# A change to a kernel

A Trainium2 kernel in raw Bass. Each change is traced through the code before it is run; then its result is given, and at the end why.

## The inputs

From the reference program:

~~~python
kernel_name = 'mk_adaln_attn_ffn_d2_seqx_r4_ca2e54'
~~~

The reference program's inputs, by name, type and shape:

~~~text
x: float32 [16, 256, 256]
fside_BxSxS_0: float32 [16, 256, 256]
itok_B_0_5: int32 [16]
itok_B_0_63: int32 [16]
condB_zX: float32 [16]
condB_zY: float32 [16]
condB_zR: float32 [16]
itok_B_0_15: int32 [16]
L0_cond_braak_embed: float32 [6, 256]
L0_attn_w_qkv: float32 [768, 256]
L0_attn_b_qkv: float32 [768]
L0_attn_w_out: float32 [256, 256]
L0_attn_b_out: float32 [256]
L0_cond2_W: float32 [64, 256, 256]
L0_cond2_b: float32 [64, 256]
L0_ffn_w_gate: float32 [704, 256]
L0_ffn_w_up: float32 [704, 256]
L0_ffn_w_down: float32 [256, 704]
L1_attn_g_norm: float32 [256]
L1_attn_W_qkv: float32 [256, 3072]
L1_attn_W_out: float32 [1024, 256]
L1_attn_pm: float32 [2, 16, 16, 64]
L1_cond2_fc1_w: float32 [1024, 256]
L1_cond2_fc1_b: float32 [1024]
L1_cond2_fc2_w: float32 [192, 1024]
L1_cond2_fc2_b: float32 [192]
L1_cond2_experts_w: float32 [16, 64, 1024]
L1_cond2_experts_b: float32 [16, 64]
L1_ffn_w_router: float32 [8, 256]
L1_ffn_W1: float32 [8, 1024, 256]
L1_ffn_b1: float32 [8, 1024]
L1_ffn_W2: float32 [8, 256, 1024]
L1_ffn_b2: float32 [8, 256]
L1_ffn_Ws1: float32 [1024, 256]
L1_ffn_bs1: float32 [1024]
L1_ffn_Ws2: float32 [256, 1024]
L1_ffn_bs2: float32 [256]
~~~

## The kernel

This version passes the check below. Parts that the changes do not touch are left out, as marked.

~~~python
from contextlib import ExitStack
import numpy as np
import concourse.bass as bass
from concourse import mybir
F32 = mybir.dt.float32
BF16 = mybir.dt.bfloat16
F32R = mybir.dt.float32r
U32 = mybir.dt.uint32
I32 = mybir.dt.int32
ALU = mybir.AluOpType
ACT = mybir.ActivationFunctionType
AX = mybir.AxisListType
B = 16
TOK = 4096
FFN = 704
# ... lines 16 to 20 left out
EPS = float(np.finfo(np.float32).eps)
class Steps:
    def __init__(self, sem):
        self.sem, self.n = sem, 0
    def up(self):
        self.n += 1
        return self.sem, 1
# ... lines 28 to 39 left out
        inst = e.matmul(out, l, r, start=k == 0, stop=k == len(pairs) - 1)
# ... lines 41 to 45 left out
def program(nc, a, out):
    ctx = ExitStack()
    with ctx:
        def sem(name):
            return ctx.enter_context(nc.semaphore(name))
        stage = []
        def tile(name, *shape, dt=F32):
            n = int(np.prod(shape))
            return folded(stage[0].enter_context(nc.sbuf_tensor(name, [128, n], dt))[:, :], shape)
# ... lines 55 to 65 left out
        banks = [ctx.enter_context(nc.psum_tensor(f"bank{i}", [128, 512], F32)) for i in range(8)]
# ... lines 67 to 80 left out
        s_const, l_ids = sem("s_const"), sem("l_ids")
        l_x = [sem(f"l_x{i}") for i in range(2)]
        s_v, s_a, s_p = sem("vector_step"), sem("scalar_step"), sem("gpsimd_step")
        vs, ac, po = Steps(s_v), Steps(s_a), Steps(s_p)
# ... lines 85 to 127 left out
        xn, ex = [xe[:, 0:FFN], xe[:, FFN:2 * FFN]], [xe[:, 2 * FFN:3 * FFN], xe[:, 3 * FFN:4 * FFN]]
# ... lines 129 to 132 left out
        l_wa, l_in, l_wc, l_bc, l_rw = sem("l_wa"), sem("l_in"), sem("l_wcat"), sem("l_bcat"), sem("l_rot")
        l_R = [sem(f"l_R{i}") for i in range(2)]
        l_wb = [sem(f"l_wb{i}") for i in range(2)]
        p_S, p_T, p_PV = sem("p_scores"), sem("p_turned"), sem("p_values")
        p_rsT, p_bc, p_wo, p_s0, p_p0, p_pv0, p_qk, p_v = (sem(f"p_{n}") for n in (
            "rsT", "bc", "wo0", "s0", "p0", "pv0", "qk0", "v0"))
        p_cat, p_txq, p_gu, p_th, p_dn, p_wt = (sem(f"p_{n}") for n in ("cat", "txq", "gu", "th", "dn", "wt"))
        v_mx, v_ri, v_on, v_xa, v_m0, v_n0, v_xlo, v_rq, v_V = (sem(f"v_{n}") for n in (
            "max", "ri", "on0", "xattn", "m0", "n0", "xlo", "rotread", "V0"))
        v_c2, v_st, v_xqlo, v_g, v_mul, v_hlo, v_xf, v_wlo = (sem(f"v_{n}") for n in (
            "c2", "steps", "xqlo", "gated", "mul", "hlo", "xffn", "wlo"))
        c_P, c_PT, c_rsT, c_bc, c_e0, c_pt0, c_x1, c_xq, c_th, c_h, c_wh = (sem(f"c_{n}") for n in (
            "P", "PT", "rsT", "bc", "e0", "pt0", "x1", "xq", "tanh", "hhi", "whi"))
        g_V, g_tq, g_rot, g_q = sem("g_V"), sem("g_tq"), sem("g_rot"), sem("g_quant")
# ... lines 147 to 369 left out
            def up(b, st, c):
                if not 0 <= b < B:
                    return
                k4 = 4 * b + 2 * st
                if c:
                    e.wait_ge(v_g, k4 + 1)
                elif st:
                    e.wait_ge(v_mul, k4)
                elif b + 3 < B:
                    e.wait_ge(c_e0, b + 4)
                else:
                    e.wait_ge(v_V, B)
                i = ((7, 5), (5, 6))[st][c]
                matmuls3(e, banks[i][:, 0:352], [
                    (cut(xqT, lambda x: x[:, k, st * 128:st * 128 + 128]),
                     cut(wuT, lambda x: x[:, k, c * 352:c * 352 + 352])) for k in range(2)]).then_inc(p_gu, 1)
# ... lines 386 to 471 left out
        def act_ab(e):
            def exps(P):
                if not 0 <= P < 8 * B:
                    return
                b, p = divmod(P, 8)
                mx, rs = mx0[b % 2], rs0[b % 2]
                if p == 0 and b >= 2:
                    e.wait_ge(p_rsT, b - 1)
                for g in range(2):
                    n = 2 * p + g
                    bank, dst = banks[2 * (P % 2) + g], Ph[P % 2][g]
                    e.wait_ge(v_mx, 2 * P + g + 1)
                    if P >= 2:
                        e.wait_ge(p_T, 2 * (P - 2) + g + 1)
                    e.activation(dst[:, 0, :], bank[:, 0:128], ACT.Exp, bias=mx[:, 0, n:n + 1], scale=1.0,
                                 accum_out=rs[:, 0, n:n + 1])
                    e.activation(dst[:, 1:3, :], bank[:, 128:384].rearrange("p (a n) -> p a n", a=2), ACT.Exp,
                                 bias=mx[:, 1, n:n + 1], scale=1.0, accum_out=rs[:, 1, n:n + 1]).then_inc(c_P, 1)
# ... lines 490 to 577 left out
            for b in range(-2, B + 2):
                for p in range(8):
# ... lines 580 to 582 left out
                    exps(P + 1)
# ... lines 584 to 603 left out
        def dve_ab(e):
# ... lines 605 to 622 left out
            def normal_out(b):
# ... lines 624 to 627 left out
                e.tensor_tensor(OT0, halves(4), OT0, ALU.mult).then_inc(v_on, 1)
            def add_attention(b):
# ... lines 630 to 632 left out
                for d in range(2):
                    inst = e.scalar_tensor_tensor(out=X[:, b, d, :], in0=halves(7)[:, d, :], scalar=b_out0[:, d:d + 1],
                                                  in1=X[:, b, d, :], op0=ALU.add, op1=ALU.add)
# ... lines 636 to 641 left out
            def first_norm(b):
# ... lines 643 to 649 left out
                e.tensor_scalar(P0[:, 0, :], P0[:, 0, :], st0[:, 4:5], None, ALU.mult)
                e.tensor_scalar(P0[:, 1, :], P0[:, 1, :], st0[:, 5:6], None, ALU.mult).then_inc(v_n0, 1)
# ... lines 652 to 656 left out
            def rotate(b, qk):
# ... lines 658 to 663 left out
                for eo in range(2):
                    inst = e.scalar_tensor_tensor(out=rt0[qk][:, eo, :, :], in0=pqk[:, eo:eo + 1, :].broadcast_to((128, 2, 256)),
                                                  scalar=b_qk0[:, 2 * qk + eo:2 * qk + eo + 1], in1=rot0[:, eo:eo + 2, :],
                                                  op0=ALU.add, op1=ALU.mult)
                inst.then_inc(v_rq, 1)
            def add_v(b):
# ... lines 670 to 676 left out
                for sub in range(2):
                    pv, bv = (x.rearrange("p (g s c d) -> p g s c d", g=4, s=2, c=4)[:, :, sub] for x in (
                        banks[7][:, :], b_v0.rearrange("p s n -> p (s n)")))
                    inst = e.tensor_tensor(Vp[b % 2][:, :, 4 * sub:4 * sub + 4, 16 * sub:16 * sub + 16], pv, bv, ALU.add)
                inst.then_inc(v_V, 1)
            def add_category(b):
# ... lines 683 to 687 left out
                e.tensor_tensor(c2.rearrange("p (s n) -> p s n", s=2), halves(5), bv, ALU.add).then_inc(v_c2, 1)
            def scales(i, P, W, src):
# ... lines 690 to 696 left out
                e.tensor_scalar(m, m, 1.0 / 6.0, 1e-12, ALU.mult, ALU.max).then_inc(*vs.up())
# ... lines 698 to 700 left out
                e.tensor_scalar(rs, rs, 1.0 - 2.0 ** -23, None, ALU.mult).then_inc(*vs.up())
            def steps(i, P, W, src):
                nb = W // 16
                r3 = qr[i % 2][0:P, 0:nb].rearrange("p (n o) -> p n o", o=1).broadcast_to((P, nb, 16))
                x, s = xn[i % 2][0:P, 0:W], ex[i % 2][0:P, 0:W]
                e.wait_ge(s_v, vs.n)
                e.tensor_tensor(x.rearrange("p (n k) -> p n k", k=16), src.rearrange("p (n k) -> p n k", k=16), r3,
                                ALU.mult).then_inc(*vs.up())
# ... lines 709 to 711 left out
                e.tensor_scalar(s, s, 1.0, MAGIC, ALU.max, ALU.mult).then_inc(v_st, 1)
# ... lines 713 to 723 left out
            def gated(b, st, c):
# ... lines 725 to 727 left out
                e.scalar_tensor_tensor(out=sg[c], in0=sg[c], scalar=1.0, in1=banks[5 + st + c][:, 0:352],
                                       op0=ALU.add, op1=ALU.mult).then_inc(v_g, 1)
            def multiply(b, st, c):
# ... lines 731 to 736 left out
                e.scalar_tensor_tensor(out=hb[st][:, c * 352:c * 352 + 352], in0=sg[c], scalar=0.5,
                                       in1=banks[i][:, 0:352], op0=ALU.mult, op1=ALU.mult).then_inc(v_mul, 1)
# ... lines 739 to 758 left out
            def add_ffn(b):
# ... lines 760 to 762 left out
                e.tensor_tensor(X[:, b], halves(6), X[:, b], ALU.add).then_inc(v_xf, 1)
# ... lines 764 to 789 left out
            for cols, scale in ((slice(0, 256), 0.25), (slice(256, 768), 1.0)):
                inst = e.scalar_tensor_tensor(out=w_qkv0[1][:, :, cols], in0=raw0[:, :, cols], scalar=scale,
                                              in1=w_qkv0[0][:, :, cols].bitcast(F32), op0=ALU.mult, op1=ALU.subtract)
            inst.then_inc(v_wlo, 1)
            e.tensor_scalar(b_qk0[:, 0:2], b_qk0[:, 0:2], 0.25, None, ALU.mult).then_inc(*vs.up())
# ... lines 795 to 843 left out
        def pool_ab(e):
            def first_query(b):
# ... lines 846 to 853 left out
                e.tensor_tensor(q0, X[:, b], bias, ALU.add).then_inc(g_tq, 1)
                e.wait_ge(g_tq, b + 1)
            def combine(b, qk):
# ... lines 857 to 863 left out
                e.wait_ge(s_p, po.n)
                e.tensor_tensor(QK0[:, 2 * qk + 1, :], rt[:, 0, 1, :], rt[:, 1, 1, :], ALU.add).then_inc(g_rot, 1)
                e.wait_ge(g_rot, 2 * b + qk + 1)
            def rounded(i, P, W):
                nb = W // 16
                x, s = xn[i % 2][0:P, 0:W], ex[i % 2][0:P, 0:W]
                m3 = qm[i % 2][0:P, 0:nb].rearrange("p (n o) -> p n o", o=1).broadcast_to((P, nb, 16))
                e.wait_ge(v_st, i + 1)
                e.tensor_tensor(x, x, s, ALU.add).then_inc(*po.up())
                e.wait_ge(s_p, po.n)
                e.tensor_tensor(x, x, s, ALU.subtract).then_inc(*po.up())
                e.wait_ge(s_p, po.n)
                f, k = divmod(i - NB, 3)
                if 0 < i <= NB:
                    e.wait_ge(p_wt, i)
                elif i > NB and k == 0:
                    e.wait_ge(p_th, 4 * f)
                elif i > NB and k == 1:
                    e.wait_ge(p_txq, f + 1)
                elif i > NB and k == 2:
                    e.wait_ge(p_th, 4 * f + 2)
                e.tensor_tensor(hq[0:P, 0:W].rearrange("p (n k) -> p n k", k=16),
                                x.rearrange("p (n k) -> p n k", k=16), m3, ALU.mult).then_inc(g_q, 1)
                e.wait_ge(g_q, i + 1)
            set_constants(e)
            e.wait_ge(s_const, 1)
            for i in range(2):
                e.memset(Vp[i], 0.0).then_inc(g_V, 1)
                e.wait_ge(g_V, i + 1)
            first_query(0)
            for n in range(8):
                rounded(n, *blocks[n][0].shape)
            for b in range(-1, B + 2):
                for p in range(8):
                    n = 8 * (b + 2) + p
                    if b == -1 and n < NB:
                        rounded(n, *blocks[n][0].shape)
                    if p == 0 and 0 <= b - 2 < B:
                        rounded(quant_of(b - 2, 1), 128, FFN)
                    if p == 1:
                        combine(b + 1, 0)
                        if 0 <= b - 2 < B:
                            rounded(quant_of(b - 2, 2), 128, FFN)
                    if p == 2:
                        combine(b + 1, 1)
                    if p == 3:
                        first_query(b + 2)
                    if p == 4 and 0 <= b - 1 < B:
                        rounded(quant_of(b - 1, 0), 128, 512)
        next_stage()
        w1, wo1, lap = pair("w1", 2, 3072), tile("wo1", 8, 256), tile("lap", 2, 256)
        gn, zs, pmv, eps1 = tile("gn", 2), tile("zs", 4, 16), tile("pmv", 8, 128), tile("eps1", 1)
        rot1 = tile("rot1", 3, 256)
        later = tile("later", 6144)
        raw1 = folded(later, (2, 3072))
        Q1 = [tile("Q1", 4, 2, 256), folded(later[:, 0:2048], (4, 2, 256))]
        V1 = [tile("V1", 2, 1024), folded(later[:, 2048:4096], (2, 1024))]
# ... lines 921 to 927 stand in the diff
        mx1, rs1 = [tile(f"mx1{i}", 4) for i in range(2)], [tile(f"rs1{i}", 4) for i in range(2)]
        l_c, l_co, l_pm = sem("l_c"), sem("l_co"), [sem(f"l_pm{i}") for i in range(2)]
# ... lines 930 to 937 stand in the diff
        proj_bank = (6, 7, 7, 6, 6, 7, 6, 7)
        def sync_c(e):
            e.wait_ge(v_xf, B)
            for dst, src in ((lap, "lap"), (gn, "gn")):
                e.dma_start(dst, a[src]).then_inc(l_c, 16)
            for i, src in enumerate(("zX", "zY", "zR")):
                e.dma_start(zs[:, i, :], a[src].broadcast_to((128, B))).then_inc(l_c, 16)
            for c in range(6):
                e.dma_start(raw1[:, :, 512 * c:512 * c + 512], a["w1"][:, :, 512 * c:512 * c + 512]).then_inc(l_w1[c // 2], 16)
            for dst, src in ((rot1, "rot1k"), (pmv[0:64], "pmv"), (wo1, "wo1")):
                e.dma_start(dst, a[src]).then_inc(l_co, 16)
            for i in range(2):
                e.dma_start(K1[i][:, :, 0:16], a["pmk"]).then_inc(l_pm[i], 16)
        def pe_c(e):
            def scores(t):
                if not 0 <= t < 8 * B:
                    return
                b, s = divmod(t, 8)
                j, par = s // 2, b % 2
                bank = [banks[2 * (t % 2) + g] for g in range(2)]
                if t >= 2:
                    e.wait_ge(c_PT1, 2 * t - 2)
                    e.wait_ge(v_PT1, t - 1)
                for g in range(2):
                    e.matmul(bank[g][:, 0:288].rearrange("p (o n) -> p o n", o=2), identb, mask(144), start=True, stop=False)
                if s == 0 and b < 2:
                    e.wait_ge(l_pm[b], 16)
                if s % 2 == 0:
                    e.wait_ge(g_r1, 8 * b + 2 * j + 2)
                for sg in range(2):
                    for eo in range(2):
                        for g in range(2):
                            at = 64 * (s % 2) + 32 * g
                            inst = e.matmul(bank[g][:, 144 * sg:144 * sg + 144],
                                            Q1[par][at:at + 32, j, eo, 128 * sg:128 * sg + 128],
                                            K1[par][at:at + 32, 4 * j + 2 * eo + sg, :], start=False, stop=sg == 1 and eo == 1)
                inst.then_inc(p_S1, 1)
            def turn_heads(t):
                if not 0 <= t < 8 * B:
                    return
                P = P1[t % 2]
                bank = [banks[2 * (t % 2) + g] for g in range(2)]
                e.wait_ge(g_n1, t + 1)
                outs = [(bank[0][:, 128 * sg:128 * sg + 128], P[:, 2 * sg, 16:144]) for sg in range(2)]
                outs.append((bank[0][0:64, 256:384], Pm1[t % 2]))
                turn(e, outs).then_inc(p_T1, 1)
                turn(e, [(bank[1][:, 128 * sg:128 * sg + 128], P[:, 2 * sg + 1, 16:144]) for sg in range(2)]
                     ).then_inc(p_T1, 1)
            def values(t):
                if not 0 <= t < 8 * B:
                    return
                b, s = divmod(t, 8)
                at = slice(128 * (s % 4), 128 * (s % 4) + 128)
                e.wait_ge(c_PT1, 2 * t + 2)
                e.wait_ge(v_PT1, t + 1)
                if s == 0:
                    e.wait_ge(c_V1, 4 * b + 4)
                if s % 4 == 0 and t:
                    e.wait_ge(c_O1, t // 4)
                    e.wait_ge(v_O1, t // 4)
                if t == 0:
                    e.wait_ge(l_co, 48)
                for sg in range(2):
                    e.matmul(banks[4 + sg][:, at], pmv[32 * sg:32 * sg + 32, s, :], PmT1[t % 2][32 * sg:32 * sg + 32, :],
                             start=True, stop=False)
                for sg in range(2):
                    for g in range(2):
                        h = 2 * s + g
                        inst = e.matmul(banks[4 + sg][64 * g:64 * g + 64, at], V1[b % 2][:, sg, 64 * h:64 * h + 64],
                                        PT1[t % 2][:, g, sg, :], start=False, stop=True)
                inst.then_inc(p_PV1, 1)
            def project(b, n):
                if not 0 <= b < B:
                    return
                j, qk = divmod(n, 2)
                if n == 0:
                    e.wait_ge(v_xrlo, b + 1)
                    if b:
                        e.wait_ge(c_V1, 4 * b - 1)
                elif n == 1:
                    if b:
                        e.wait_ge(c_V1, 4 * b)
                elif n == 2:
                    e.wait_ge(v_x1r, 8 * b + 2)
                elif n == 3:
                    if b + 1 < B:
                        e.wait_ge(v_t7, b + 2)
                    else:
# ... lines 1026 to 1032 stand in the diff
                    if b >= 2:
                        e.wait_ge(v_back, b - 1)
                    else:
                        e.wait_ge(v_x1r, 8 * b + 3)
                else:
                    e.wait_ge(v_x1r, 8 * b + n - 1)
                if b == 0:
                    e.wait_ge(v_w1, 2 * qk + 2)
                for eo in range(2):
                    c = qk * 1024 + eo * 512 + j * 128
                    inst = matmuls3(e, halves(proj_bank[n])[:, eo, :], [
                        (cut(w1, lambda x: x[:, k, c:c + 128]), cut(xr[b % 2], lambda x: x[:, k, :])) for k in range(2)])
                inst.then_inc(p_qk1, 1)
            def project_v(b, sg, c):
                if not 0 <= b < B:
                    return
                if b == 0:
                    e.wait_ge(v_w1, 6)
                if sg == 0:
                    e.wait_ge(v_x1r, 8 * b + 7 + c)
                else:
                    e.wait_ge(c_V1, 4 * b + c + 1)
                sl = slice(sg * 128, sg * 128 + 128)
                matmuls3(e, banks[6 + c][:, :], [
                    (cut(xr[b % 2], lambda x: x[:, k, sl]),
                     cut(w1, lambda x: x[:, k, 2048 + c * 512:2048 + c * 512 + 512])) for k in range(2)]
                ).then_inc(p_V1, 1)
            def back(b, d):
                if not 0 <= b < B:
                    return
                if d == 0:
                    e.wait_ge(c_O1, 2 * b + 2)
                    e.wait_ge(v_O1, 2 * b + 2)
                    if b + 2 < B:
                        e.wait_ge(v_x1r, 8 * (b + 2) + 3)
                    elif b:
                        e.wait_ge(v_back, b)
                matmuls(e, halves(7)[:, d, :], [(wo1[:, f, d * 128:d * 128 + 128], OT1[:, f, :])
                                                for f in range(8)]).then_inc(p_back, 1)
            def laplace(b):
                if not 0 <= b < B:
                    return
                if b == 0:
                    e.wait_ge(l_c, 80)
                    e.wait_ge(v_xf, B)
                else:
                    e.wait_ge(v_x1r, 8 * (b - 1) + 1)
                for w in range(2):
                    inst = matmuls(e, halves(6)[:, w, :], [(lap[:, k, w * 128:w * 128 + 128], X[:, b, k, :])
                                                           for k in range(2)])
                inst.then_inc(p_lap, 1)
            def squares(b):
                if not 0 <= b < B:
                    return
                e.wait_ge(c_sq, b + 1)
                if b:
                    e.wait_ge(v_x1r, 8 * (b - 1) + 4)
                matmuls(e, banks[6][:, 0:256], [(ones, fu[:, k, :]) for k in range(2)]).then_inc(p_one, 1)
            for b in range(-2, B + 1):
                for s in range(8):
                    t = 8 * b + s
                    scores(t + 1)
                    if s == 0:
                        project(b + 1, 0)
                    if s == 1:
                        laplace(b + 2)
                    if s == 2:
                        project(b + 1, 3)
                    if s == 3:
                        back(b - 1, 1)
                    if s == 4:
                        project(b + 1, 4)
                    if s == 5:
                        project(b + 1, 6)
                    if s == 6:
                        project_v(b + 1, 0, 0)
                    if s == 7:
                        project_v(b + 1, 1, 0)
                    turn_heads(t)
                    values(t - 1)
                    if s == 0:
                        project(b + 1, 1)
                    if s == 1:
                        project(b + 1, 2)
                    if s == 2:
                        back(b - 1, 0)
                    if s == 3:
                        squares(b + 2)
                    if s == 4:
                        project(b + 1, 5)
                    if s == 5:
                        project(b + 1, 7)
                    if s == 6:
                        project_v(b + 1, 0, 1)
                    if s == 7:
                        project_v(b + 1, 1, 1)
        def act_c(e):
            def exps(t):
                if not 0 <= t < 8 * B:
                    return
                if t >= 2:
                    e.wait_ge(p_T1, 2 * t - 2)
                for g in range(2):
                    bank = banks[2 * (t % 2) + g]
                    e.wait_ge(v_mx1, 2 * t + g + 1)
                    for sg in range(2):
                        n = 2 * sg + g
                        inst = e.activation(P1[t % 2][:, n, :], bank[:, 144 * sg:144 * sg + 144], ACT.Exp,
                                            bias=mx1[t % 2][:, 2 * g + sg:2 * g + sg + 1], scale=1.0,
                                            accum_out=rs1[t % 2][:, n:n + 1])
                inst.then_inc(c_P1, 1)
            def copy_turned(t):
                if not 0 <= t < 8 * B:
                    return
                bank = banks[2 * (t % 2)]
                e.wait_ge(p_T1, 2 * t + 1)
                if t >= 2:
                    e.wait_ge(p_PV1, t - 1)
                e.activation(PT1[t % 2][:, 0], bank[:, 0:256].rearrange("p (a n) -> p a n", a=2), ACT.Copy).then_inc(c_PT1, 1)
                e.activation(PmT1[t % 2][0:64], bank[0:64, 256:384], ACT.Copy).then_inc(c_PT1, 1)
            def out_copy(t):
                if not 0 <= t < 8 * B or t % 4 != 3:
                    return
                b, half = t // 8, t // 4 % 2
                e.wait_ge(p_PV1, t + 1)
                if b:
                    e.wait_ge(p_back, 2 * b)
                else:
                    e.wait_ge(v_w1, 6)
                e.activation(OT1[:, 4 * half:4 * half + 4, 0:128], quarters(4), ACT.Copy).then_inc(c_O1, 1)
            def values_copy(b, sg, c):
                if not 0 <= b < B:
                    return
                e.wait_ge(p_V1, 4 * b + 2 * sg + c + 1)
                if b >= 2:
                    e.wait_ge(p_PV1, 8 * (b - 1))
                e.activation(V1[b % 2][:, sg, 512 * c:512 * c + 512], banks[6 + c][:, :], ACT.Copy).then_inc(c_V1, 1)
            def square(b):
                if not 0 <= b < B:
                    return
                e.wait_ge(v_t7, b + 1)
                e.activation(fu, fa, ACT.Square).then_inc(c_sq, 1)
            def root(b):
                if not 0 <= b < B:
                    return
                e.wait_ge(p_one, b + 1)
                e.wait_ge(g_eps, 1)
                if b:
                    e.wait_ge(v_xn, b)
                e.activation(rt1, banks[6][:, 0:256], ACT.Ln, bias=eps1[:, 0:1], scale=1.0 / 256.0).then_inc(c_rt, 1)
                e.wait_ge(c_rt, 2 * b + 1)
                e.activation(rt1, rt1, ACT.Exp, scale=-0.5).then_inc(c_rt, 1)
            def x_high(b):
                if not 0 <= b < B:
                    return
                e.wait_ge(v_xn, b + 1)
                if b >= 2:
                    e.wait_ge(p_V1, 4 * (b - 1))
                e.activation(xr[b % 2][0], fa, ACT.Copy).then_inc(c_xr, 1)
            def split_weights(c):
                e.wait_ge(l_w1[c // 2], 32)
                e.activation(w1[0][:, :, 512 * c:512 * c + 512], raw1[:, :, 512 * c:512 * c + 512], ACT.Copy,
                             scale=0.125 if c < 2 else 1.0).then_inc(c_w1, 1)
            for b in range(-2, B + 1):
                for s in range(8):
                    t = 8 * b + s
                    if s == 4:
                        root(b + 2)
                    exps(t + 1)
                    if s == 0:
                        values_copy(b, 1, 1)
                    if s == 7:
                        values_copy(b + 1, 0, 1)
                    copy_turned(t)
                    if s % 4 == 0:
                        out_copy(t - 1)
                    if s == 2:
                        square(b + 2)
                    if s == 5:
                        x_high(b + 2)
                    if s == 6:
                        values_copy(b + 1, 0, 0)
                    if s == 7:
                        values_copy(b + 1, 1, 0)
                    if b == -2 and s < 6:
                        split_weights(s)
        def dve_c(e):
            def maxima(t):
                if not 0 <= t < 8 * B:
                    return
                e.wait_ge(p_S1, t + 1)
                if t >= 2:
                    e.wait_ge(c_P1, t - 1)
                for g in range(2):
                    e.tensor_reduce(mx1[t % 2][:, 2 * g:2 * g + 2],
                                    banks[2 * (t % 2) + g][:, 0:288].rearrange("p (a n) -> p a n", a=2),
                                    AX.X, ALU.max, negate=True).then_inc(v_mx1, 1)
            def invert(t):
                if not 0 <= t < 8 * B:
                    return
                e.wait_ge(c_P1, t + 1)
                e.reciprocal(rs1[t % 2], rs1[t % 2]).then_inc(v_ri1, 1)
            def copy_turned(t):
                if not 0 <= t < 8 * B:
                    return
                e.wait_ge(p_T1, 2 * t + 2)
                if t >= 2:
                    e.wait_ge(p_PV1, t - 1)
                e.tensor_copy(PT1[t % 2][:, 1], banks[2 * (t % 2) + 1][:, 0:256].rearrange("p (a n) -> p a n", a=2)
                              ).then_inc(v_PT1, 1)
            def out_copy(t):
                if not 0 <= t < 8 * B or t % 4 != 3:
                    return
                b, half = t // 8, t // 4 % 2
                e.wait_ge(p_PV1, t + 1)
                if b:
                    e.wait_ge(p_back, 2 * b)
                else:
                    e.wait_ge(v_w1, 6)
                e.tensor_copy(OT1[:, 4 * half:4 * half + 4, 128:256], quarters(5)).then_inc(v_O1, 1)
            def rotate(b, n):
                if not 0 <= b < B:
                    return
                k, pp = 8 * b + n, halves(proj_bank[n])
                e.wait_ge(p_qk1, k + 1)
                if k == 0:
                    e.wait_ge(l_co, 48)
                if k >= 2:
                    e.wait_ge(g_r1, k - 1)
                e.tensor_tensor(ta1[n % 2], pp, rot1[:, 0:2, :], ALU.mult)
                e.tensor_tensor(tb1[n % 2], pp, rot1[:, 1:3, :], ALU.mult).then_inc(v_x1r, 1)
            def differences(b):
                if not 0 <= b < B:
                    return
                y, zR, zN = X[:, b], zs[:, 2, b:b + 1], zs[:, 3, b:b + 1]
                if b:
                    e.wait_ge(p_one, b)
                    e.wait_ge(v_xrlo, b)
                else:
                    e.wait_ge(s_v, vs.n)
                e.tensor_scalar(fa, y, zN, zR, ALU.mult, ALU.add).then_inc(*vs.up())
                e.tensor_tensor(fu[:, :, 1:255], y[:, :, 0:254], y[:, :, 2:256], ALU.add)
                e.tensor_scalar(fu[:, :, 0:1], y[:, :, 1:2], 2.0, None, ALU.mult)
                e.tensor_scalar(fu[:, :, 255:256], y[:, :, 254:255], 2.0, None, ALU.mult).then_inc(*vs.up())
            def field(b):
                if not 0 <= b < B:
                    return
                y, zX, zY = X[:, b], zs[:, 0, b:b + 1], zs[:, 1, b:b + 1]
                e.wait_ge(s_v, vs.n)
                e.tensor_tensor(fa, fa, y, ALU.mult).then_inc(*vs.up())
                e.scalar_tensor_tensor(out=fu, in0=y, scalar=-2.0, in1=fu, op0=ALU.mult, op1=ALU.add).then_inc(*vs.up())
                e.wait_ge(s_v, vs.n)
                e.scalar_tensor_tensor(out=fa, in0=fu, scalar=zY, in1=fa, op0=ALU.mult, op1=ALU.add).then_inc(*vs.up())
                e.wait_ge(s_v, vs.n)
                e.wait_ge(p_lap, b + 1)
                e.scalar_tensor_tensor(out=fa, in0=halves(6), scalar=zX, in1=fa, op0=ALU.mult, op1=ALU.add
                                       ).then_inc(v_t7, 1)
            def normalize(b):
# ... lines 1291 to 1299 stand in the diff
                if not 0 <= b < B:
                    return
                e.wait_ge(c_xr, b + 1)
                e.tensor_tensor(xr[b % 2][1], fa, xr[b % 2][0].bitcast(F32), ALU.subtract).then_inc(v_xrlo, 1)
            def add_back(b):
                if not 0 <= b < B:
                    return
                e.wait_ge(p_back, 2 * b + 2)
                e.tensor_tensor(X[:, b], halves(7), X[:, b], ALU.add).then_inc(v_back, 1)
            def split_weights(c):
                cols = slice(512 * c, 512 * c + 512)
                e.wait_ge(c_w1, c + 1)
                e.scalar_tensor_tensor(out=w1[1][:, :, cols], in0=raw1[:, :, cols], scalar=0.125 if c < 2 else 1.0,
                                       in1=w1[0][:, :, cols].bitcast(F32), op0=ALU.mult, op1=ALU.subtract
                                       ).then_inc(v_w1, 1)
            e.wait_ge(l_c, 80)
            e.tensor_scalar(zs[:, 3, :], zs[:, 2, :], -1.0, None, ALU.mult).then_inc(*vs.up())
            for b in range(-2, B + 1):
                for s in range(8):
                    t = 8 * b + s
                    invert(t)
                    if s == 1:
                        rotate(b + 1, 1)
                    if s == 2:
                        rotate(b + 1, 2)
                    if s == 4:
                        add_back(b - 1)
                    if s == 5:
                        rotate(b + 1, 5)
                    if s == 6:
                        rotate(b + 1, 7)
                    maxima(t + 1)
                    if s == 0:
                        rotate(b + 1, 0)
                    if s == 2:
                        rotate(b + 1, 3)
                    if s == 4:
                        rotate(b + 1, 4)
                    if s == 5:
                        rotate(b + 1, 6)
                    copy_turned(t)
                    if s % 4 == 0:
                        out_copy(t - 1)
                    if s == 0:
                        differences(b + 2)
                    if s == 1:
                        field(b + 2)
                    if s == 4:
                        normalize(b + 2)
                    if s == 5:
                        x_low(b + 2)
                    if b == -2 and s < 6:
                        split_weights(s)
        def pool_c(e):
            def normal(t):
                if not 0 <= t < 8 * B:
                    return
                P, r = P1[t % 2], rs1[t % 2].rearrange("p (n o) -> p n o", o=1)
                e.wait_ge(v_ri1, t + 1)
                e.tensor_tensor(P[:, :, 16:144], P[:, :, 16:144], r.broadcast_to((128, 4, 128)), ALU.mult).then_inc(*po.up())
                if t >= 2:
                    e.wait_ge(p_T1, 2 * t - 2)
                e.wait_ge(s_p, po.n)
                e.tensor_tensor(Pm1[t % 2].rearrange("p (n m) -> p n m", n=4), P[:, :, 0:16], r.broadcast_to((128, 4, 16)),
                                ALU.mult).then_inc(g_n1, 1)
                e.wait_ge(g_n1, t + 1)
            def combine(b, n):
                if not 0 <= b < B:
                    return
                j, qk = divmod(n, 2)
                k, ta, tb = 8 * b + n, ta1[n % 2], tb1[n % 2]
                e.wait_ge(v_x1r, k + 1)
                if b >= 2:
                    e.wait_ge(p_S1, 8 * (b - 1))
                elif b == 1:
                    e.wait_ge(v_w1, 6)
                if qk:
                    ta, tb = (x.rearrange("p m (g s) -> p m g s", g=2) for x in (ta, tb))
                    out = [K1[b % 2][:, 4 * j + 2 * eo:4 * j + 2 * eo + 2, 16:144] for eo in range(2)]
                else:
                    out = [Q1[b % 2][:, j, eo, :] for eo in range(2)]
                e.tensor_tensor(out[0], ta[:, 0], ta[:, 1], ALU.subtract).then_inc(*po.up())
                e.wait_ge(s_p, po.n)
                e.tensor_tensor(out[1], tb[:, 0], tb[:, 1], ALU.add).then_inc(g_r1, 1)
                e.wait_ge(g_r1, k + 1)
            e.wait_ge(v_xf, B)
            e.memset(eps1, EPS).then_inc(g_eps, 1)
            e.wait_ge(g_eps, 1)
            for b in range(-2, B + 1):
                for s in range(8):
                    t = 8 * b + s
                    normal(t)
                    if s == 0:
                        combine(b + 1, 0)
                    if s == 1:
                        combine(b + 1, 1)
                    if s == 2:
                        combine(b + 1, 2)
                        combine(b + 1, 3)
                    if s == 4:
                        combine(b + 1, 4)
                    if s == 5:
                        combine(b + 1, 5)
                        combine(b + 1, 6)
                    if s == 6:
                        combine(b + 1, 7)
        next_stage()
        stage.pop().close()
# ... lines 1408 to 1417 left out
        l_d, l_dw = sem("l_d"), [sem(f"l_dw{i}") for i in range(3)]
        l_f2c, l_e, l_y = sem("l_f2c"), [sem(f"l_e{i}") for i in range(2)], [sem(f"l_y{i}") for i in range(2)]
        p_upD, p_trD, p_dnD, p_tyD, p_rtD = (sem(f"p_{n}D") for n in ("up", "tr", "dn", "ty", "rt"))
        c_gD, c_f2, c_yr = (sem(f"c_{n}D") for n in ("g", "f2", "yr"))
        v_hD, v_xD, v_f2, v_RD, v_yD, v_lg = (sem(f"v_{n}D") for n in ("h", "x", "f2", "R", "y", "lg"))
        c_wD, v_wD, WD = c_w1, v_w1, 6
        fixed_d = ((f1, f1raw[0], 0), (f1, f1raw[1], 512), (f2a, f2araw, 0))
        def sync_d(e):
            e.wait_ge(v_back, B)
# ... lines 1427 to 1455 left out
            def up(b, n):
                if not 0 <= b < B:
                    return
                k = 4 * b + n
                e.wait_ge(v_xD, b + 1)
                if b == 0:
                    e.wait_ge(v_wD, WD + n // 2 + 1)
                if k >= 4:
                    e.wait_ge(c_gD, k - 3)
                for m in range(2):
                    f = 2 * n + m
                    inst = matmuls3(e, halves(n)[:, m, :], [
                        (cut(f1, lambda x: x[:, k_, f * 128:f * 128 + 128]), cut(xD[b % 2], lambda x: x[:, k_, :]))
                        for k_ in range(2)])
                inst.then_inc(p_upD, 1)
# ... lines 1471 to 1550 left out
        def dve_d(e):
# ... lines 1552 to 1575 left out
            def rows(b):
# ... lines 1577 to 1581 left out
                e.tensor_tensor(R[:, 2 * b:2 * b + 2, :], halves(6), sb, ALU.add).then_inc(v_RD, 1)
            def add_bias(b):
# ... lines 1584 to 1589 left out
                e.tensor_scalar(y[:, 0, :], py[:, 0, :], f2b[:, 0:1], None, ALU.add)
                e.tensor_scalar(y[0:64, 1, :], py[0:64, 1, :], f2b[0:64, 1:2], None, ALU.add)
                e.wait_ge(l_e[b % 2], 32 * (b // 2 + 1))
                e.tensor_scalar(y[64:128, 1, :], py[64:128, 1, :], eb[b % 2][64:128, cb:cb + 1], None, ALU.add
# ... lines 1594 to 1606 left out
            e.tensor_scalar(sb2, sb2, SCALE, None, ALU.mult).then_inc(*vs.up())
# ... lines 1608 to 1637 left out
        l_z, l_s, l_i = sem("l_z"), sem("l_s"), sem("l_i")
        l_ew1, l_ew2, l_er, l_ex, l_eb, l_o, l_cg = ([sem(f"l_{n}{i}") for i in range(k)] for n, k in (
            ("ew1", 2), ("ew2", 2), ("er", 2), ("ex", 2), ("eb", 2), ("o", 2), ("cg", 4)))
        l_out = sem("l_out")
        p_upE, p_trE, p_dnE, c_gE, v_hE, v_xT, v_oE = p_upD, p_trD, p_dnD, c_gD, v_hD, v_xD, v_RD
        c_w1E, v_w1E, c_w2E, v_w2E = c_w1, v_w1, sem("c_w2E"), sem("v_w2E")
        v_route, v_cb, p_rank, c_gate, g_const = sem("v_route"), sem("v_cb"), sem("p_rank"), sem("c_gate"), sem("g_const")
# ... lines 1645 to 1725 left out
            def up(m, n):
                par, u = m % 2, weights_of(m)
                w = w1e[u % 2]
                e.wait_ge(v_w1E, WE + u + 1)
                e.wait_ge(v_xT, tiles_done(m + 1))
                e.wait_ge(c_gE, quarters_done(m - 1) + n + 1)
                for i in range(2):
                    f = 2 * n + i
                    inst = matmuls3(e, halves(n)[:, i, :], [
                        (cut(w, lambda x: x[:, c, f * 128:f * 128 + 128]), cut(xTE[par], lambda x: x[:, c, :]))
                        for c in range(2)])
                inst.then_inc(p_upE, 1)
# ... lines 1738 to 1815 left out
        def dve_e(e):
# ... lines 1817 to 1837 left out
            def result(m):
                par, pr, r = m % 2, halves(5 + m % 2), m - B
                e.wait_ge(p_dnE, tiles_done(m + 1))
                if m < B:
                    x = R[:, 2 * m:2 * m + 2, :]
                    e.scalar_tensor_tensor(out=x, in0=pr, scalar=SCALE, in1=x, op0=ALU.mult, op1=ALU.add
                                           ).then_inc(v_oE, 1)
                else:
# ... lines 1846 to 1848 left out
                    e.tensor_tensor(oE[par], pr, bv, ALU.add).then_inc(v_oE, 1)
            def routing():
# ... lines 1851 to 1867 left out
                e.tensor_tensor(Mm, oh[0], oh[1], ALU.add).then_inc(v_route, 1)
# ... lines 1869 to 1878 left out
                for s in (1, 2, 4, 8, 16):
                    e.wait_ge(s_v, vs.n)
                    e.tensor_tensor(oth[:, s:32, :], cur[:, s:32, :], cur[:, 0:32 - s, :], ALU.add).then_inc(*vs.up())
# ... lines 1882 to 1886 left out
                e.tensor_scalar(pad, incl[:, 31, :], float(T - 1), None, ALU.add).then_inc(*vs.up())
# ... lines 1888 to 1895 left out
                for s in (1, 2, 4):
                    e.wait_ge(s_v, vs.n)
                    e.tensor_tensor(oth[:, s:8], cur[:, s:8], cur[:, 0:8 - s], ALU.add).then_inc(*vs.up())
# ... lines 1899 to 1906 left out
                e.tensor_tensor(flat(pos), flat(pos), flat(rank), ALU.add).then_inc(*vs.up())
                e.wait_ge(s_v, vs.n)
                e.tensor_tensor(pos, pos, eight(base), ALU.add).then_inc(*vs.up())
                for k in range(2):
                    e.wait_ge(s_v, vs.n)
                    e.tensor_tensor(pr8, pos, oh[k], ALU.mult).then_inc(*vs.up())
                    e.wait_ge(s_v, vs.n)
                    e.tensor_reduce(slf[:, k, :], pr8, AX.X, ALU.add).then_inc(*vs.up())
# ... lines 1915 to 1921 left out
                e.tensor_reduce(eidf, cmp_, AX.X, ALU.add).then_inc(*vs.up())
# ... lines 1923 to 1929 left out
            def gates():
                e.wait_ge(c_gate, 1)
                e.tensor_reduce(gs, gt, AX.X, ALU.add).then_inc(*vs.up())
# ... lines 1933 to 1935 left out
                e.scalar_tensor_tensor(out=G[:, 1, :], in0=G[:, 1, :], scalar=SCALE, in1=gs, op0=ALU.mult, op1=ALU.mult)
                e.tensor_scalar(G[:, 0, :], gs, SCALE, None, ALU.mult).then_inc(*vs.up())
            def combine(j):
                C = cbuf[j % 4]
                e.wait_ge(l_cg[j % 4], 32 * (j // 4 + 1))
                e.scalar_tensor_tensor(out=R[:, j, :], in0=C[0], scalar=G[:, 0, j:j + 1], in1=R[:, j, :],
                                       op0=ALU.mult, op1=ALU.add).then_inc(*vs.up())
                e.wait_ge(s_v, vs.n)
                e.scalar_tensor_tensor(out=R[:, j, :], in0=C[1], scalar=G[:, 1, j:j + 1], in1=R[:, j, :],
                                       op0=ALU.mult, op1=ALU.add).then_inc(v_cb, 1)
# ... lines 1946 to 2048 left out
def kernel(**inputs):
# ... lines 2050 to 2087 left out
    A["gn"] = g["L1_attn_g_norm"].reshape(2, 128).T
    ev = (np.arange(16)[:, None] * 64 + 2 * np.arange(32)[None, :]).ravel()
    cols = np.concatenate([ev, ev + 1, 1024 + ev, 1025 + ev, np.arange(2048, 3072)])
    A["w1"] = T2(g["L1_attn_W_qkv"][:, cols])
# ... lines 2092 to 2135 left out
~~~

## The check

Each version is built for the chip and then run in the instruction-level simulator with its race detector on. The run must end, and the outputs must be finite and agree with the reference within bounds. A version can fail by a data race, a semaphore race, a deadlock, NaN or inf, wrong values, a read of memory that it has not written, or a refusal by the build. The simulator fills memory that was never written with NaN and refuses most reads of bytes that still belong to an earlier tile.

## Change 1, to the kernel above

~~~diff
--- before.py
+++ after.py
@@ -921,7 +921,7 @@
         OT1 = folded(later[:, 4096:6144], (8, 256))
         K1 = [tile(f"K1{i}", 16, 144) for i in range(2)]
         xr = [pair(f"xr{i}", 2, 256) for i in range(2)]
-        fa, fu, rt1 = tile("fa", 2, 256), tile("fu", 2, 256), tile("rt1", 256)
+        fa, fu, rt1, rn1 = tile("fa", 2, 256), tile("fu", 2, 256), tile("rt1", 256), tile("rn1", 256)
         ta1, tb1 = [tile(f"ta1{i}", 2, 256) for i in range(2)], [tile(f"tb1{i}", 2, 256) for i in range(2)]
         P1, Pm1 = [tile(f"P1{i}", 4, 144) for i in range(2)], [tile(f"Pm1{i}", 64) for i in range(2)]
         PT1, PmT1 = [tile(f"PT1{i}", 2, 2, 128) for i in range(2)], [tile(f"PmT1{i}", 128) for i in range(2)]
@@ -930,8 +930,8 @@
         l_w1 = [sem(f"l_w1{c}") for c in range(3)]
         p_S1, p_T1, p_PV1, p_qk1, p_V1, p_lap, p_one, p_back = (sem(f"p_{n}") for n in (
             "S1", "T1", "PV1", "qk1", "V1", "lap", "one", "back"))
-        v_mx1, v_ri1, v_PT1, v_O1, v_t7, v_xn, v_xrlo, v_x1r, v_back, v_w1 = (sem(f"v_{n}") for n in (
-            "mx1", "ri1", "PT1", "O1", "t7", "xn", "xrlo", "x1r", "back", "w1"))
+        v_mx1, v_ri1, v_PT1, v_O1, v_t7, v_rn, v_xn, v_xrlo, v_x1r, v_back, v_w1 = (sem(f"v_{n}") for n in (
+            "mx1", "ri1", "PT1", "O1", "t7", "rn", "xn", "xrlo", "x1r", "back", "w1"))
         c_P1, c_PT1, c_V1, c_O1, c_sq, c_rt, c_xr, c_w1 = (sem(f"c_{n}") for n in (
             "P1", "PT1", "V1", "O1", "sq", "rt", "xr", "w1"))
         g_n1, g_r1, g_eps = sem("g_n1"), sem("g_r1"), sem("g_eps")
@@ -1026,7 +1026,7 @@
                         e.wait_ge(v_x1r, 8 * b + 1)
                 elif n == 4:
                     if b + 1 < B:
-                        e.wait_ge(c_rt, 2 * b + 3)
+                        e.wait_ge(v_rn, 2 * b + 3)
                     else:
                         e.wait_ge(v_x1r, 8 * b + 4)
                 elif n == 5:
@@ -1291,9 +1291,19 @@
                 if not 0 <= b < B:
                     return
                 e.wait_ge(c_rt, 2 * b + 2)
+                if b:
+                    e.wait_ge(v_xn, b)
+                e.scalar_tensor_tensor(out=rn1, in0=banks[6][:, 0:256], scalar=256.0 * EPS, in1=rt1,
+                                       op0=ALU.add, op1=ALU.mult).then_inc(v_rn, 1)
+                e.wait_ge(v_rn, 2 * b + 1)
+                e.scalar_tensor_tensor(out=rn1, in0=rn1, scalar=-0.5 / 256.0, in1=rt1, op0=ALU.mult, op1=ALU.mult
+                                       ).then_inc(*vs.up())
+                e.wait_ge(s_v, vs.n)
+                e.scalar_tensor_tensor(out=rn1, in0=rn1, scalar=1.5, in1=rt1, op0=ALU.add, op1=ALU.mult).then_inc(v_rn, 1)
+                e.wait_ge(v_rn, 2 * b + 2)
                 e.wait_ge(v_t7, b + 1)
                 for k in range(2):
-                    inst = e.scalar_tensor_tensor(out=fa[:, k, :], in0=fa[:, k, :], scalar=gn[:, k:k + 1], in1=rt1,
+                    inst = e.scalar_tensor_tensor(out=fa[:, k, :], in0=fa[:, k, :], scalar=gn[:, k:k + 1], in1=rn1,
                                                   op0=ALU.mult, op1=ALU.mult)
                 inst.then_inc(v_xn, 1)
             def x_low(b):
~~~

### Trace

1. Hunks, in order.
 - Hunk 1 adds an SBUF tile `rn1` of 256 F32, 1 KiB per partition.
 - Hunk 2 adds the semaphore `v_rn`.
 - Hunk 3 changes the wait of `project(b, 4)` on PE, whose output is bank 6, from `c_rt` 2b+3 to `v_rn` 2b+3.
 - Hunk 4 puts three Vector `scalar_tensor_tensor` instructions in `normalize`. The first reads `banks[6][:, 0:256]` and `rt1`, and all write `rn1`. `v_rn` rises twice per batch and `s_v` once. The final scaling reads `rn1` instead of `rt1`.

2. Space. The printed tiles of this stage add up roughly: `w1` 48 KiB, `later` 24, `wo1` 8, `K1` 18, `Q1` and `V1` 8 each for the fresh copies, `xr` 8, `ta1`/`tb1` 8, and the smaller tiles about 24, so near 155 KiB. `X` adds 32 KiB. The outer constants are in left-out lines, so the total cannot be formed; growth is 1 KiB. Likewise `v_rn` is one more semaphore, and the total count is not printed in full. Nothing printed points to an overflow of either.

3. Are the new operands legal? The first instruction takes in0 from PSUM and in1 from SBUF, with an immediate scalar. The Trainium skill, on PSUM, allows VectorE one tensor input from PSUM per instruction, and this has exactly one. The other two take `rn1` and `rt1`, both SBUF tiles over 128 partitions and both F32. Output is F32 in SBUF. The shapes are all [128, 256]. Legal.

4. Is the arithmetic right? `squares` puts S, the sum of squares, in bank 6. `root` forms r = exp(-0.5·ln(S/256 + eps)), with `eps1` set to EPS. The new lines give (S + 256·EPS)·r, then times -0.5/256 times r, which is -0.5·(S/256 + EPS)·r². The third gives (1.5 + that)·r. That is one Newton step for the inverse root, so the values remain sound.

5. Are the reads ordered, first trip b=0 (outer b=-2, s=4)? `normalize(0)` waits `c_rt` 2. ACT raises that after the Exp, which itself waits `c_rt` 1 after Ln, so the bank holds S, ACT has finished reading it and `rt1` is final. The first new instruction raises `v_rn` to 1, and the second waits for `v_rn` 1. The second raises `s_v`, and the third waits `s_v` at `vs.n`. The third raises `v_rn` to 2, and `e.wait_ge(v_rn, 2)` precedes the scaling. Every read after write on `rn1` has a wait.

6. Write after read on `rn1` and `rt1`, middle trip b=5. `normalize(5)` waits `v_xn` 5, raised at the end of `normalize(4)`, before overwriting `rn1`. `root(5)` waits `v_xn` 5 before Ln overwrites `rt1`; the scaling behind that count comes after all reads of `rt1` by the three new instructions. Closed by those two waits.

7. Who writes bank 6 after the new Vector read? For `squares(0)` at outer -2, s=3, the next PE writer is `project(0, 0)` at outer -1, s=0, behind `e.wait_ge(v_xrlo, b + 1)`, and `x_low(0)` runs after `normalize(0)` through `c_xr` and `v_xn`. For later batches the next writer is `project(b, 4)` in the same s=4 step, which is why hunk 3 moved its wait. Its count: `project(b, 4)` follows `squares(b+1)`, and the first `v_rn` increment of `normalize(b+1)` brings the total to 2(b+1)+1 = 2b+3. The number matches the bank read. The bank hazard is covered.

8. Can that wait be met, though? The new provider is on the Vector queue, the old one was on ACT. Vector order within one outer step at s=4:
 - `invert(t)`
 - `add_back(b - 1)`
 - `maxima(t + 1)`
 - `rotate(b + 1, 4)`
 - `copy_turned(t)`
 - `out_copy(t - 1)`
 - `normalize(b + 2)`
 So `rotate(b + 1, 4)` stands before `normalize(b + 2)`. Its first line is `e.wait_ge(p_qk1, k + 1)` with k = 8(b+1)+4.

9. Run the first trips. At outer b=-2, `rotate(-1, 4)` returns at once because -1 is out of range, and `project(-1, 4)` does too. `normalize(0)` runs, `v_rn` = 2. At outer b=-1, PE issues `project(0, 0)`, `project(0, 1)`, `project(0, 2)` and `project(0, 3)` over s=0..2, so `p_qk1` reaches 4. At s=4 PE reaches `project(0, 4)`: 0+1 < 16, so it waits `v_rn` ≥ 3.

10. On Vector at outer b=-1, s=4: `invert(-4)`, `maxima(-3)` and `add_back(-2)` all return. `rotate(0, 4)` has k=4 and waits `p_qk1` ≥ 5. The fifth increment can come only from the PE projection with n=4, since PE's queue is in program order and `project(0, 5)` comes behind it in the same step. That projection is blocked on `v_rn` ≥ 3. The third `v_rn` increment is the first new instruction of `normalize(1)`, which sits behind `rotate(0, 4)` in Vector's strict FIFO. No other code raises `v_rn` or `p_qk1` in this stage.

11. Could the old wait have had the same knot? `c_rt` 3 came from ACT's `root(1)`, at the head of ACT's s=4 step. It needs `p_one` 2 from `squares(1)` at PE s=3, already issued, plus `g_eps` and `v_xn` 1 from `normalize(0)`. None depends on `rotate(0, 4)`, so there was no cycle. The cycle is created by hunk 3.

12. Does anything fail before it? Earlier stages are untouched. Outer b=-2 was ordered in steps 5 and 7. At outer -1, `squares(1)` waits `v_x1r` 4, met by `rotate(0, 3)` at s=2. Nothing there fails first.

13. Weighing. The cycle is PE `project(0, 4)` → `v_rn` 3 → Vector `normalize(1)` behind `rotate(0, 4)` → `p_qk1` 5 → PE `project(0, 4)`. It depends on queue order alone, so it should occur on every schedule. Space and semaphore count stay unproved but have no printed evidence against them. The forecast is a deadlock at the first batch's fifth projection.

Verdict before the run: it deadlocks (chance of passing: 2 in 100).

### Result

The version deadlocked.

~~~text
DeadlockException: Deadlock detected!
simulate(): machine quiescent with 20 timeline(s) still parked — deadlock:
  Core 0: PE waits for DVE, DVE waits for PE.
  Core 0: PE is stuck at I-25950 (EventSemaphore, just before k
~~~

## Trying a fix

Step 10 found this fault. The message has PE waiting for DVE and DVE for PE: `v_rn` 3 against `p_qk1` 5. The stuck instruction `I-25950` is likely the wait of `project(0, 4)`; the line is cut there. The repair must put `normalize` ahead of `rotate(b + 1, 4)`, keeping the wait that protects bank 6.

~~~diff
--- before.py
+++ after.py
@@ -1345,4 +1345,5 @@
                         rotate(b + 1, 3)
                     if s == 4:
+                        normalize(b + 2)
                         rotate(b + 1, 4)
                     if s == 5:
@@ -1355,6 +1356,4 @@
                     if s == 1:
                         field(b + 2)
-                    if s == 4:
-                        normalize(b + 2)
                     if s == 5:
                         x_low(b + 2)
~~~

`normalize(b + 2)` now needs only `root(b + 2)`, fed by `squares(b + 2)` at s=3, and `field` at s=1; neither needs `rotate(b + 1, 4)`. `maxima(t + 1)` still comes first, and its scores precede the blocked projection. The counts of `v_rn` and `s_v` stay consistent because the calls are built in the new order. The remaining risk is the 1 KiB tile, which shifts later tiles over bytes of left-out stages. That weighs little. Chance of passing: 88 in 100.

The patched version passed the check.

The pass confirms that the cycle is gone; the patched version was not run on a chip. The patch cures the fault and keeps all of change 1, but `rotate(b + 1, 4)` now stands behind the whole of `normalize`. "The repair must" is too strong: the first new instruction alone, issued ahead, feeds the wait. "Needs only" is false: `e.wait_ge(v_xn, b)` counts too, met by the previous batch. The tile-shift risk guessed at left-out stages. The printed part of the message names no semaphore: `v_rn` 3 and `p_qk1` 5 come from steps 9 and 10.

## Why change 1 failed

The deciding rule is that a wait cannot be fed by an instruction queued behind one that itself needs work held back by that wait. It comes from the Trainium skill's PSUM page, by which the Vector queue is strict FIFO and matmuls run in program order, and from the order of the calls in the code. Before the change the wait was on `c_rt`, fed by ACT's `root`. A chip would hang too, by the same queues and counts (not run).

The trace in hindsight. The forecast of a deadlock was right, and step 10 decided it; steps 8 and 9 supply the order and the earlier increments. Step 11 correctly names the old ACT source that avoided the knot.

Step 2 rested on left-out lines for total space and semaphore count. The runs close those doubts: the failing version built and ran to a deadlock, and the patched version passes with `rn1` and `v_rn` unchanged. The failing run passed through the Newton arithmetic of step 4 for batch 0 only and gave no outputs to compare, but the patched version keeps those lines and meets the check.

To carry over. When a wait is moved from one engine's semaphore to another's, find the new increment's place in its producer's queue and list every wait ahead of it. If one of those waits needs the waiting instruction, or anything queued behind it, directly or through another engine, the correct count does not help.
